# A change to a kernel

A Trainium2 kernel in raw Bass. Each change is traced through the code before it is run; then its result is given, and at the end why.

## The inputs

From the reference program:

~~~python
kernel_name = 'mk_gnn_ffn_d2_gnn_r8_f85f87'
~~~

The reference program's inputs, by name, type and shape:

~~~text
x: float32 [6250, 256]
src: int32 [200000]
dst: int32 [200000]
L0_gnn_W: float32 [256, 8, 32]
L0_gnn_att_src: float32 [8, 32]
L0_gnn_att_dst: float32 [8, 32]
L0_gnn_bias: float32 [256]
L0_ffn_gamma: float32 [256]
L0_ffn_beta: float32 [256]
L0_ffn_Wr: float32 [256, 8]
L0_ffn_br: float32 [8]
L0_ffn_W1: float32 [8, 256, 512]
L0_ffn_b1: float32 [8, 512]
L0_ffn_W2: float32 [8, 512, 256]
L0_ffn_b2: float32 [8, 256]
L1_gnn_W_f: float32 [128, 256]
L1_gnn_W_b: float32 [128, 256]
L1_gnn_bias_param: float32 [256]
L1_ffn_gate_w: float32 [256, 8]
L1_ffn_gate_b: float32 [8]
L1_ffn_w1: float32 [8, 256, 1024]
L1_ffn_b1: float32 [8, 1024]
L1_ffn_w2: float32 [8, 1024, 256]
L1_ffn_b2: float32 [8, 256]
~~~

## The kernel

This version passes the check below. Parts that the changes do not touch are left out, as marked.

~~~python
from contextlib import ExitStack
import concourse.bass as bass
from concourse import mybir
F32 = mybir.dt.float32
BF16 = mybir.dt.bfloat16
I32 = mybir.dt.int32
ALU = mybir.AluOpType
ACT = mybir.ActivationFunctionType
AX = mybir.AxisListType
P = 128
EPS = 1e-5
NEG_BIG = -1.0e38
CH = 16
# ... lines 14 to 20 left out
BLK = 256
# ... lines 22 to 26 left out
    def __init__(self, x, src, gat_W, w1, w2):
        self.N, self.D = x.shape
        self.E = src.shape[0]
        self.H = gat_W.shape[1]
        self.HD = gat_W.shape[2]
        self.NT = -(-self.N // P)
        self.TAIL = self.N - (self.NT - 1) * P
        self.NX1, self.F1 = w1.shape[0], w1.shape[2]
        self.NX2, self.F2 = w2.shape[0], w2.shape[2]
        self.CAP = -(-5 * self.N // (4 * self.NX2))
        self.CT = -(-self.CAP // P)
        self.HW = self.HD + 1
        self.W = self.H * self.HW + 1
        self.G1 = (2 * self.N + self.NX1 * (TOK1 - 1)) // TOK1
        self.G2 = self.NX2 * -(-self.CAP // TOK2)
        self.ROWS = self.NT * P
        self.BLOCKS = -(-self.E // BLK)
        self.BG = -(-(self.BLOCKS + 1) // P)
        self.PARTS = -(-self.E // P)
        self.PG = -(-self.PARTS // P)
        self.BATCH = -(-(self.BLOCKS + self.NT) // STEPS)
        self.SG = -(-(self.BATCH * STEPS + STEPS) // P)
        self.SUPER = 2 * -(-(self.PARTS + self.N) // (2 * P))
        assert self.ROWS > self.N and self.PG * P <= self.BG * P * (BLK // P)
        assert self.NT == GROUP * GROUP
        self.G1 += self.G1 % 2
        self.G2 += self.G2 % 2
        assert self.D == 2 * P and self.NT % GROUP == 0
class Core:
    def __init__(self, nc, ctx):
        self.nc, self.ctx = nc, ctx
        self.used = []
    def sem(self, name):
        self.used.append(self.nc.alloc_semaphore(name))
        return self.used[-1]
# ... lines 62 to 65 left out
    def sems(self, name, n):
        return [self.sem(f"{name}_{j}") for j in range(n)]
    def sb(self, ctx, name, shape, dt=F32):
        return ctx.enter_context(self.nc.sbuf_tensor(name, shape, dt))
    def ps(self, ctx, name, shape, dt=F32):
        return ctx.enter_context(self.nc.psum_tensor(name, shape, dt))
    def dram(self, name, shape, dt=F32):
        return self.nc.dram_tensor(name, shape, dt, kind="Internal").ap()
class Chain:
    def __init__(self, eng, sem, start=0):
        self.eng, self.sem, self.n = eng, sem, start
    def mark(self, ins):
        ins.then_inc(self.sem, 1)
        self.n = self.n + 1
    def link(self, ins):
        self.mark(ins)
        self.eng.wait_ge(self.sem, self.n)
# ... lines 83 to 85 left out
    def __init__(self, nc, engine, row, depth, lag, top):
        self.nc, self.engine, self.row, self.depth, self.lag, self.top = nc, engine, row, depth, lag, top
        self.at = {}
# ... lines 89 to 97 left out
def staged(eng, steps, stages, depth, tables=()):
    def tick(i, j):
        for s, stage in stages:
            back, slot = (0, j - s) if j >= s else (1, j - s + depth)
            if not isinstance(i, int):
                stage(i - back, slot, i * depth + (j - s), False)
            elif 0 <= i * depth + j - s < steps:
                stage(i - back, slot, i * depth + j - s, i == back)
    def fetch(i):
        for table in tables:
            table.fetch(i)
    rounds = steps // depth
    for i in range(2):
        fetch(i)
        for j in range(depth):
            tick(i, j)
    with eng.Fori(2, rounds) as i:
        fetch(i)
        for j in range(depth):
            tick(i, j)
    if any(lag for lag, _ in stages):
        fetch(rounds)
    for j in range(max(lag for lag, _ in stages)):
        tick(rounds, j)
# ... lines 122 to 125 left out
def setup(k, S, ins, C):
    nc = k.nc
    ld = k.sem("weights_loaded")
# ... lines 129 to 131 left out
    with ExitStack() as ctx:
# ... lines 133 to 138 left out
        pt = k.ps(ctx, "wfb_ps", [P, 4, P])
        block = ctx.enter_context(nc.Block())
        def row(v):
# ... lines 142 to 198 left out
def project_nodes(k, S, C, tag, x_res, rhs, n_out, out_sb, xn_all=None, load_x=None, affine=None, zeroed=(), xn_rows=None):
# ... lines 200 to 206 left out
    tp = k.sem(f"{tag}_rows_transposed")
# ... lines 208 to 213 left out
    with ExitStack() as ctx:
# ... lines 215 to 220 left out
        xn = k.sb(ctx, f"{tag}_xn", [P, GROUP, S.D])
        xT = k.sb(ctx, f"{tag}_xT", [P, GROUP, 2, P])
        pt = k.ps(ctx, f"{tag}_pt", [P, 2, 512])
# ... lines 224 to 228 left out
        def _(sp):
            if load_x is not None:
                sp.wait_ge(xl, 1)
                full, tail = rows_of(load_x, S)
                for g in range(S.NT // GROUP):
                    hi = min((g + 1) * GROUP, S.NT - 1)
# ... lines 235 to 330 left out
                def transpose(j):
                    pe.wait_ge(ln, g * ops + (head + (j + 1) * per_row))
                    if j >= 2:
                        pe.wait_ge(tc, g * GROUP + (j - 1))
                    for c in range(2):
                        last = pe.transpose(pt[:, j % 2, c * P:(c + 1) * P], xn[:, j, c * P:(c + 1) * P],
                                            C.ident[:, :])
                    last.then_inc(tp, 1)
# ... lines 339 to 354 left out
def store_gat_tables(k, S, C, pr, T):
# ... lines 356 to 358 left out
    with ExitStack() as ctx:
        rest = k.sb(ctx, "terms_rest", [P, S.NT, S.H])
        block = ctx.enter_context(nc.Block())
        @block.sync
        def _(sp):
            sp.wait_ge(ca, 3)
            for i in range(S.NT // GROUP):
                a, b = i * GROUP, (i + 1) * GROUP
                sp.dma_start(T.h[a * P:b * P, :].rearrange("(i p) d -> p i d", p=P), pr[:, a:b, 0:S.W]).then_inc(st, 16)
# ... lines 368 to 379 left out
def edge_lists(k, S, ins, T):
    nc = k.nc
    BG = S.BG
    full = S.E // (BLK * P)
    rest = S.BLOCKS - 1 - full * P
    tail = S.E - (S.BLOCKS - 1) * BLK
    assert full == BG - 1 and 0 < rest < P - 1 and 0 < tail < BLK
    pd = k.sem("edge_pads_written")
    ld = k.sem("edge_lists_loaded")
    ch = k.sem("edge_lists_chain")
    st = k.sem("edge_lists_stored")
    with ExitStack() as ctx:
# ... lines 392 to 400 left out
        hi = k.sb(ctx, "src_hi", [P, BG * BLK], BF16)
        lo = k.sb(ctx, "src_lo", [P, BG * BLK], BF16)
        block = ctx.enter_context(nc.Block())
        src, dst = ins["src"], ins["dst"]
        at = full * P * BLK
# ... lines 406 to 409 left out
        def _(pool):
            pool.memset(si[:, full, :], FAR_SRC).then_inc(pd, 1)
            pool.memset(di[:, full, :], FAR_DST).then_inc(pd, 1)
            pool.memset(di[0:1, 0, 0:1], -1).then_inc(pd, 1)
# ... lines 414 to 427 left out
        def _(sp):
            sp.wait_ge(pd, 3)
            for out, data in loads:
                sp.dma_start(out, data, allow_slow_non_contiguous=True).then_inc(ld, 16)
# ... lines 432 to 441 left out
            for n, out, data in stores:
                sp.wait_ge(ch, n)
                sp.dma_start(out, data).then_inc(st, 16)
            sp.wait_ge(st, 16 * len(stores))
        @block.vector
        def _(dve):
# ... lines 448 to 450 left out
            dve.wait_ge(pd, 3)
            dve.wait_ge(ld, 16 * len(loads))
# ... lines 453 to 461 left out
            c.mark(dve.scalar_tensor_tensor(out=flat(low), in0=flat(hi_i), scalar=-float(P), in1=flat(si),
                                            op0=ALU.mult, op1=ALU.add))
            c.mark(dve.scalar_tensor_tensor(out=val[:, :, :], in0=di[:, :, own], scalar=float(S.NT), in1=hi_i[:, :, :],
# ... lines 465 to 515 stand in the diff
    zr = k.sem("zeros_written")
    ch = k.sem("tables_chain")
    io = k.sem("tables_iota")
    rr = k.sem("step_rows_counted")
    bp = k.sem("step_rows_spread")
    bs = k.sem("step_blocks_ready")
# ... lines 522 to 528 left out
    bi = k.sem("unit_parts_ready")
    ub = k.sem("unit_first_spread")
    ws = k.sem("step_windows_stored")
    sg = k.sems("step_rows_gathered", SG)
    sd = k.sem("step_rows_local")
    sv = k.sem("step_rows_stored")
# ... lines 535 to 545 stand in the diff
        e0 = k.sb(ctx, "block_first_window", [1, NB], I32)
        e1 = k.sb(ctx, "block_last_window", [1, NB], I32)
        gf = k.sb(ctx, "window_first", [1, NB])
        gl_f = k.sb(ctx, "window_last", [1, NB])
        row = k.sb(ctx, "step_count_rows", [1, 2, NB])
# ... lines 551 to 558 left out
        sb = k.sb(ctx, "step_block", [P, SG])
# ... lines 560 to 568 left out
        pc = k.sb(ctx, "part_units_summed", [P, PG])
        pl = k.sb(ctx, "part_places", [P, PG], I32)
# ... lines 571 to 602 stand in the diff
            pieces = []
            if lo:
                pieces.append((out[0:1, lo:PG], bass.AP(tensor=dst.tensor, offset=first + lo * P, ap=[[PG * P, 1], [P, PG - lo], [1, 1]])[:, :, 0]))
                pieces.append((out[1:rows, :], bass.AP(tensor=dst.tensor, offset=first + PG * P, ap=[[PG * P, rows - 1], [P, PG], [1, 1]])[:, :, 0]))
# ... lines 607 to 616 left out
        def _(sp):
            ends = dst[0:(NB - 1) * BLK].rearrange("(a b e) -> a b e", a=1, e=BLK)
            last = dst[(NB - 1) * BLK:S.E].rearrange("(a e) -> a e", a=1)
            sp.dma_start(d0[:, 0:NB - 1], ends[:, :, 0], allow_slow_non_contiguous=True).then_inc(ld, 16)
            sp.dma_start(d1[:, 0:NB - 1], ends[:, :, BLK - 1], allow_slow_non_contiguous=True).then_inc(ld, 16)
            sp.dma_start(d0[:, NB - 1:NB], last[:, 0:1]).then_inc(ld, 16)
            sp.dma_start(d1[:, NB - 1:NB], last[:, S.E - (NB - 1) * BLK - 1:]).then_inc(ld, 16)
            sp.wait_ge(pd, 1)
            for out, data in part_loads:
# ... lines 626 to 632 stand in the diff
            sp.wait_ge(us, 16 * PG)
            sp.dma_start(us_r[:, :, :], T.steps[0:NQ * P, :].rearrange("(s p) c -> p s c", p=P),
                         allow_slow_non_contiguous=True).then_inc(ur, 16)
            for j in range(SG):
# ... lines 637 to 643 left out
                                 allow_slow_non_contiguous=True).then_inc(sv, 16)
                sp.wait_ge(xc, j + 1)
# ... lines 646 to 658 stand in the diff
            pool.memset(pe_i[:, 1, :], 1).then_inc(io, 1)
            pool.memset(pe_i[:, 2, :], 0).then_inc(io, 1)
            pool.wait_ge(io, 3)
            pool.memset(pe_i[0:1, 2, 0:1], -1).then_inc(pd, 1)
# ... lines 663 to 665 left out
            for j in range(PG):
                pool.indirect_dma_start(
                    out=T.steps[:, :], out_offset=bass.IndirectOffsetOnAxis(ap=pl[:, j:j + 1], axis=0),
                    in_=pv[:, j, :], in_offset=None).then_inc(us, 16)
            pool.wait_ge(bs, 1)
            for j in range(SG):
# ... lines 672 to 684 stand in the diff
            dve.memset(zero[:, :], 0.0).then_inc(zr, 1)
            c.mark(dve.memset(zrow[:, :], 0.0))
            c.mark(dve.memset(row[:, :, :], 0.0))
# ... lines 688 to 692 left out
            dve.wait_ge(pd, 1)
# ... lines 694 to 699 left out
            dve.nop(nofuse=True).then_inc(ut, 1)
            dve.wait_ge(ld, 64)
# ... lines 702 to 711 left out
            dve.nop(nofuse=True).then_inc(rr, 1)
# ... lines 713 to 715 left out
            dve.nop(nofuse=True).then_inc(ui, 1)
# ... lines 717 to 726 left out
            c.link(dve.tensor_tensor(sw[:, :], kn[:, 0:SG], ss[:, :], ALU.subtract))
            c.link(dve.tensor_scalar(sw[:, :], sw[:, :], float(S.NT - 1), None, ALU.min))
# ... lines 729 to 742 stand in the diff
                                              pg[:, A_COL:A_COL + 2 * NQ].rearrange("p (s c) -> p c s", c=2)[:, a, :], 0.0,
# ... lines 744 to 761 stand in the diff
            c.link(dve.tensor_scalar(w_i[:, :], w_i[:, :], P.bit_length() - 1, None, ALU.arith_shift_right))
            c.mark(dve.tensor_copy(C.swin[:, :], w_i[0:1, :]))
# ... lines 764 to 767 left out
        def _(pe):
# ... lines 769 to 775 left out
            for j in range(SG):
                pe.wait_ge(sg[j], 16)
                if j >= 1:
                    pe.wait_ge(xc, j)
# ... lines 780 to 813 stand in the diff
    NB = S.BATCH
    RING = 4
    FEATS = W - 1
# ... lines 817 to 824 left out
    li = k.sems("gat_sources_loaded", RING)
    lg = k.sems("gat_flags_loaded", RING)
    lt = k.sems("gat_targets_loaded", 2)
    ga = k.sems("gat_rows_gathered", RING)
# ... lines 829 to 833 left out
    vr = k.sem("gat_dst_terms_read")
# ... lines 835 to 838 left out
    cs = k.sem("gat_tile_carries_ready")
# ... lines 840 to 850 left out
    with ExitStack() as ctx:
# ... lines 852 to 885 left out
        def until(eng, sem, value):
            if not isinstance(value, int) or value > 0:
                eng.wait_ge(sem, value)
# ... lines 889 to 902 left out
        def _(sp):
            sp.dma_start(tab[:, :], T.window.rearrange("(b k) -> b k", b=1)).then_inc(wt, 16)
            def turn(n):
                sp.wait_ge(ot, n + 1)
                sp.nop(nofuse=True)
                until(sp, oc, n)
                sp.nop(nofuse=True)
                sp.dma_start_transpose(ob[:, :, :], oT[:, :, :].rearrange("p t e -> p (t e)")).then_inc(tr, 16)
            def slot(n, i, a):
# ... lines 912 to 918 left out
                sp.dma_start(idx[:, b, :], T.idx[bass.ds(n, 1), :, :].rearrange("a p t -> p (a t)")).then_inc(li[b], 16)
# ... lines 920 to 925 left out
                sp.dma_start(lst[:, b, :, :], T.least[:, bass.ds(n * TILES, TILES)].partition_broadcast(H)).then_inc(lg[b], 16)
# ... lines 927 to 933 left out
        def _(pool):
            pool.iota(sel_i[:, :], pattern=[[H, TILES]], base=0, channel_multiplier=-1).then_inc(io, 1)
            def slot(n, i, a):
# ... lines 937 to 942 left out
                for t in range(TILES):
                    pool.indirect_dma_start(
                        out=g[:, b, t, :], out_offset=None, in_=T.h[:, :],
                        in_offset=bass.IndirectOffsetOnAxis(ap=idx[:, b, t:t + 1], axis=0)).then_inc(ga[b], 16)
            rounds(pool, slot, 0)
        @block.scalar
        def _(act):
# ... lines 950 to 970 left out
            def onehots(n, a):
                b = a % RING
                if a >= RING:
                    act.wait_ge(sc, n * STEPS - STEPS * (RING - 1))
                act.wait_ge(tr, n * 16 + 16)
                nc.scalar.copy(o[:, b, :, :], ob[:, :, :]).then_inc(oc, 1)
# ... lines 977 to 1117 left out
        def _(pe):
# ... lines 1119 to 1122 left out
            def factors(j, a):
# ... lines 1124 to 1127 left out
                first = o[0:1, a % RING, 0, :]
# ... lines 1129 to 1197 left out
def gat_finish(k, S, C, acc, x_res, x_dram):
    nc = k.nc
    NT, H, HD, HW, D = S.NT, S.H, S.HD, S.HW, S.D
    NG = NT // GROUP
# ... lines 1202 to 1211 left out
        last = NG - 1
# ... lines 1213 to 1251 left out
        for at in range(0, flat.shape[1], ZCOLS):
# ... lines 1253 to 1256 left out
def gnn_split(k, S, C, T, z, x_res, zb3):
    nc = k.nc
    NG, W = S.NT // GROUP, S.D
# ... lines 1260 to 1300 left out
            def rest(out, data, n, g):
                dve.wait_ge(pc, 3 * g + n)
                dve.tensor_tensor(out[:, :, 0:P], data[:, :, 0:P], zf3[:, g % 2, :, n - 1, :], ALU.subtract)
                return dve.tensor_tensor(out[:, :, P:2 * P], data[:, :, P:2 * P], zb3[:, at(g), n - 1, :], ALU.subtract)
# ... lines 1305 to 1334 left out
def gnn_dense(k, S, C, T, z, x_res, zb3, acc):
    nc = k.nc
    NT, NQ, NC = S.NT, S.SUPER, CHUNKS
# ... lines 1338 to 1342 left out
    HITS = 2
    PAIRS = CHUNK * DUO // HITS
# ... lines 1345 to 1361 left out
    with ExitStack() as ctx:
# ... lines 1363 to 1375 left out
        py = k.ps(ctx, "back_ps", [P, 512])
# ... lines 1377 to 1396 left out
            def load(q):
                if q >= SLOTS:
                    sp.wait_ge(oh, NC // DUO * (q - SLOTS + 1))
                sp.dma_start(ct[:, q % SLOTS, :, :].rearrange("p a u -> p (a u)"), T.codes[q, :, :])\
                  .then_inc(cl[q % SLOTS], 16)
            def turn(q):
                sp.wait_ge(ae, NC * (q + 1))
                if q:
                    sp.wait_ge(te, 16 * q)
                if q >= SLOTS:
                    sp.wait_ge(yf, PARTS * ((q - SLOTS) // 2 + 1))
                sp.dma_start_transpose(AV[:, q % SLOTS, :].rearrange("p (h n) -> p h n", h=NT),
                                       AT[:, q % 2, :, :].rearrange("p h v -> p (h v)")).then_inc(te, 16)
# ... lines 1410 to 1416 left out
        def _(pool):
            pool.iota(i2_i[:, :], pattern=[[1, 2 * P]], base=0, channel_multiplier=0).then_inc(io, 1)
            for s in range(NQ):
# ... lines 1420 to 1422 left out
                pool.indirect_dma_start(
                    out=zfv[:, s % SLOTS, :], out_offset=None, in_=T.zf3[:, :],
                    in_offset=bass.IndirectOffsetOnAxis(ap=C.vnode[:, s:s + 1], axis=0)).then_inc(zg[r % 2], 16)
        @block.vector
        def _(dve):
# ... lines 1428 to 1433 left out
            def onehots(q, r, k, c):
                n = c // DUO % SLOTS
                if c == 0:
                    dve.wait_ge(cl[k % SLOTS], r * 16 + 16)
                until(dve, bu, q * NC + (c + DUO - DUO * SLOTS))
                at = slice(CHUNK * c, CHUNK * (c + DUO))
                for out, w, a in ((ol, P, 1), (oj, NT, 0)):
                    shape = [P, PAIRS, w, HITS]
                    last = dve.tensor_tensor(out[:, n, :, :, :],
                                             ct[:, k % SLOTS, a, at].rearrange("p (u t) -> p u t", t=HITS).unsqueeze(2)
                                             .to_broadcast(shape),
                                             io_b[:, 0:w, :].unsqueeze(1).to_broadcast(shape), ALU.is_equal)
                last.then_inc(oh, 1)
# ... lines 1447 to 1466 left out
            def sums(q, k, c):
                if c == 1 and 2 <= k <= NQ + 1:
                    add_back(q, k)
                if c % 2 and c <= 2 * HALF - 1 and 3 <= k <= NQ + 2:
                    add_front(q, k, c)
                if c == 2 * HALF and 1 <= k <= NQ:
                    sum_back(q, k)
# ... lines 1474 to 1496 left out
        def _(pe):
# ... lines 1498 to 1525 left out
            def front(q, r, k, c):
# ... lines 1527 to 1529 left out
                chunk, first = front_at(k, c)
# ... lines 1531 to 1549 left out
def gnn_finish(k, S, C, T, z, acc, x_res):
    nc = k.nc
    NT = S.NT
    PER = 4
    parts = [(a, min(a + PER, NT)) for a in range(0, NT, PER)]
    xl = k.sems("residual_loaded", NT // GROUP)
    tp = k.sem("front_turned")
# ... lines 1557 to 1559 left out
    with ExitStack() as ctx:
        yfT = z[:, :, :].rearrange("p n d -> p (n d)")[:, NT * P:2 * NT * P]
        y = k.sb(ctx, "front_scaled_sb", [P, 2, PER, P])
        pt = k.ps(ctx, "front_turn_ps", [P, 2, PER, P])
# ... lines 1564 to 1579 left out
        def _(dve):
            for n, (a, b) in enumerate(parts):
                shape = [P, b - a, P]
# ... lines 1583 to 1602 left out
def route(k, S, C, tag, tok, logits, bias, choices, n_exp, capacity, src_of, dst_of, weight, gtab):
    nc = k.nc
    NT, X = S.NT, n_exp
    groups = S.G1 if capacity is None else S.G2
# ... lines 1607 to 1615 left out
    RING = 4
    with ExitStack() as ctx:
# ... lines 1618 to 1636 left out
        gc = k.sb(ctx, f"{tag}_gcmp", [P, groups, X])
        gw = k.sb(ctx, f"{tag}_gw", [P, groups])
        sl_i = k.sb(ctx, f"{tag}_slot_int", [P, NT], I32)
        hi = k.sb(ctx, f"{tag}_slot_tile", [P, choices, NT])
        lo = k.sb(ctx, f"{tag}_slot_lane", [P, choices, NT])
# ... lines 1642 to 1649 left out
        pt = k.ps(ctx, f"{tag}_total_ps", [P, 512])
# ... lines 1651 to 1657 left out
        def _(dve):
# ... lines 1659 to 1670 left out
            if choices == 2:
# ... lines 1672 to 1678 left out
                dve.nop(nofuse=True).then_inc(ex, 1)
# ... lines 1680 to 1684 left out
            else:
                c.link(tt(pv[:, :, :], lg[:, :, :], wide(mx[:, 0, :]), ALU.subtract))
                dve.nop(nofuse=True).then_inc(ex, 1)
# ... lines 1688 to 1696 left out
            dve.nop(nofuse=True).then_inc(mr, 1)
# ... lines 1698 to 1747 left out
            dve.wait_ge(ou, choices * NT)
# ... lines 1749 to 1766 left out
        def _(pe):
# ... lines 1768 to 1770 left out
            pe.matmul(pt[:, 0:NT * X], C.ones[:, :], flat, start=True, stop=True).then_inc(rk, 1)
            for m in range(choices * NT):
# ... lines 1773 to 1779 stand in the diff
    D = S.D
    wl = k.sems(f"{tag}_weights_loaded", 2)
    xl = k.sems(f"{tag}_rows_loaded", 2)
    tp = k.sem(f"{tag}_rows_turned")
# ... lines 1784 to 1788 left out
    ys = k.sems(f"{tag}_out_stored", 2)
    with ExitStack() as ctx:
# ... lines 1791 to 1795 left out
        xT = k.sb(ctx, f"{tag}_rows_T", [P, 2, 2, tok])
        hT = k.sb(ctx, f"{tag}_hidden", [P, FC, tok])
        yo = k.sb(ctx, f"{tag}_out_rows", [P, 2, Q, D])
# ... lines 1799 to 1804 stand in the diff
            def load(i, b, t, first):
                e = expert_of(sp, t)
                if not first:
                    sp.wait_ge(yc, (t - 1) * Q)
                    sp.nop(nofuse=True)
                sp.dma_start(w1s[:, b, :, :], w1[bass.ds(e, 1), :, :].rearrange("a (c p) f -> p (a c) f", p=P)).then_inc(wl[b], 16)
# ... lines 1811 to 1817 stand in the diff
                if t >= 2:
                    pool.wait_ge(tp, 2 * (t - 1))
                for q in range(Q):
                    pool.indirect_dma_start(
                        out=xr[:, t % 2, q, :], out_offset=None, in_=xn[:, :],
                        in_offset=bass.IndirectOffsetOnAxis(ap=src_of[:, t * Q + q:t * Q + q + 1], axis=0)).then_inc(xl[t % 2], 16)
            def put(t):
                pool.wait_ge(yc, (t + 1) * Q)
                for q in range(Q):
                    pool.indirect_dma_start(
                        out=y[:, :], out_offset=bass.IndirectOffsetOnAxis(ap=dst_of[:, t * Q + q:t * Q + q + 1], axis=0),
                        in_=yo[:, t % 2, q, :], in_offset=None).then_inc(ys[t % 2], 16)
# ... lines 1830 to 1835 stand in the diff
                pool.wait_ge(ys[b], 16 * Q * (groups // 2))
        @block.tensor
        def _(pe):
            def turn(i, b, t, first):
                pe.wait_ge(xl[b], i * (16 * Q) + 16 * Q)
                if not (first and b == 0):
                    pe.wait_ge(tc, t * 2)
                for c in range(2):
                    for q in range(Q):
                        last = pe.transpose(px[:, c, q * P:(q + 1) * P], xr[:, b, q, c * P:(c + 1) * P], C.ident[:, :])
                    last.then_inc(tp, 1)
            def hidden(i, b, t, first):
# ... lines 1848 to 1856 left out
            def outs(i, b, t, first):
                pe.wait_ge(hc, t * FC + FC)
                for q in range(Q):
                    if not (first and b == 0 and q < 2):
                        pe.wait_ge(yc, t * Q + (q - 1))
                    for f in range(FC):
# ... lines 1863 to 1869 stand in the diff
                for f in range(FC):
                    act.wait_ge(hp, t * FC + (f + 1))
# ... lines 1872 to 1878 stand in the diff
                for c in range(2):
                    dve.wait_ge(tp, t * 2 + (c + 1))
                    if not first:
                        dve.wait_ge(hp, (t - 1) * FC)
                    dve.tensor_copy(xT[:, b, c, :], px[:, c, 0:tok]).then_inc(tc, 1)
            def outs(i, b, t, first):
                if not first:
                    dve.wait_ge(ys[b], i * (16 * Q))
# ... lines 1887 to 1893 stand in the diff
    parts = NT // GROUP
    gt = k.sems(f"{tag}_rows_taken", parts)
# ... lines 1896 to 1899 left out
    with ExitStack() as ctx:
# ... lines 1901 to 1906 left out
        def load(eng):
            for g in range(parts):
                for n in range(choices):
                    own = rows[n * S.ROWS:(n + 1) * S.ROWS, :].rearrange("(i p) d -> p i d", p=P)
                    at = slice(g * GROUP, (g + 1) * GROUP)
                    eng.dma_start(y[:, n, at, :], own[:, at, :]).then_inc(gt[g], 16)
        @block.vector
        def _(dve):
            c = Chain(dve, ch)
            shape = [P, GROUP, D]
            if guard:
                c.link(dve.memset(lim[:, :], 0.0))
            for g in range(parts):
                at = slice(g * GROUP, (g + 1) * GROUP)
                for n in range(choices):
                    dve.wait_ge(wd, g * choices + n + 1)
# ... lines 1923 to 1929 left out
                    ins = dve.tensor_tensor(x_res[:, at, :], x_res[:, at, :], v, ALU.add)
                    if n == choices - 1:
                        ins.then_inc(dn, 1)
# ... lines 1933 to 1935 left out
        def _(act):
            for g in range(parts):
                act.wait_ge(gt[g], 16 * choices)
# ... lines 1939 to 1966 left out
def gnn_moe_kernel(nc, ins, out):
    S = Shapes(ins["x"], ins["src"], ins["L0_gnn_W"], ins["L0_ffn_W1"], ins["L1_ffn_w1"])
    NT, D, H = S.NT, S.D, S.H
    with ExitStack() as top:
        k = Core(nc, top)
        C, T = Namespace(), Namespace()
        C.ident = k.sb(top, "ident", [P, P])
        C.ones = k.sb(top, "ones", [P, P])
        C.iota = k.sb(top, "iota", [P, P])
        C.upper = k.sb(top, "upper", [P, P])
        C.lower = k.sb(top, "lower", [P, P])
        C.wiota = k.sb(top, "wiota", [P, NT])
        C.eps = k.sb(top, "eps", [P, 1])
        C.one = k.sb(top, "one", [P, 1])
        C.waug = k.sb(top, "w_aug", [P, 2, D + 2 * H])
        C.wfb = k.sb(top, "w_fb", [P, 2, D])
        C.wr = k.sb(top, "w_router", [P, 2, S.NX1])
        C.wg = k.sb(top, "w_gate", [P, 2, S.NX2])
        C.br = k.sb(top, "b_router", [P, S.NX1])
        C.bg = k.sb(top, "b_gate", [P, S.NX2])
        C.gat_bias = k.sb(top, "gat_bias", [P, D])
        C.gnn_bias = k.sb(top, "gnn_bias", [P, D])
        C.gamma = k.sb(top, "gamma", [P, D])
        C.beta = k.sb(top, "beta", [P, D])
        C.in_deg = k.sb(top, "in_deg", [P, NT])
        C.out_deg = k.sb(top, "out_deg", [P, NT])
# ... lines 1993 to 1998 stand in the diff
        T.zf3 = k.dram("zf_piece_rows", [NT * P, 3 * P], BF16)
        T.gnn = k.dram("gnn_part_rows", [S.BG * P * SUB, 2 * P])
        T.gat = k.dram("gat_block_rows", [S.BG * P, 4 * BLK])
        T.idx = k.dram("gat_batch_sources", [S.SG * P // STEPS, P, TILES], I32)
        T.local = k.dram("gat_step_targets", [S.SG * P, BLK], BF16)
        T.flags = k.dram("gat_tile_flags", [S.SG * P * SUB, 2 * P])
        T.least = k.dram("gat_tile_least", [2, S.SG * P * SUB])
        T.window = k.dram("gat_step_windows", [S.SG * P], I32)
        T.hi = k.dram("source_his", [P, S.BG * BLK], BF16)
        T.lo = k.dram("source_los", [P, S.BG * BLK], BF16)
        T.steps = k.dram("unit_steps", [(S.SUPER + 1) * P, 2])
        T.codes = k.dram("unit_codes", [S.SUPER, P, 2 * P], BF16)
        T.xn = k.dram("normal_rows", [S.ROWS, D])
        T.y1 = k.dram("moe1_rows_out", [2 * S.ROWS + S.G1 * TOK1, D])
        T.y2 = k.dram("moe2_rows_out", [S.ROWS + S.G2 * TOK2, D])
# ... lines 2014 to 2020 left out
        with ExitStack() as gat:
            C.adst = k.sb(gat, "a_dst_pieces", [P, NT, 3 * H], BF16)
            with ExitStack() as ctx:
                x0 = k.sb(ctx, "x_in", [P, NT, D])
                pr = k.sb(ctx, "gat_products", [P, NT, D + 2 * H])
                project_nodes(k, S, C, "gat", x0, C.waug, D + 2 * H, pr, load_x=ins["x"], zeroed=[T.y1[0:2 * S.ROWS, :], T.y2[0:S.ROWS, :]])
                store_gat_tables(k, S, C, pr, T)
# ... lines 2028 to 2034 stand in the diff
                weight = k.sb(ctx, f"{tag}_weight", [P, choices, NT])
                gtab = k.sb(ctx, f"{tag}_group_expert", [1, groups], I32)
                with ExitStack() as inner:
                    xn = k.sb(inner, f"{tag}_xn_all", [P, NT, D])
                    logits = k.sb(inner, f"{tag}_raw_logits", [P, NT, X])
                    project_nodes(k, S, C, tag, x_res, rhs, X, logits, xn_all=xn, affine=affine, xn_rows=T.xn)
                    route(k, S, C, tag, tok, logits, bias, choices, X, capacity, src_of, dst_of, weight, gtab)
                per = groups // X
                if capacity is None:
                    def expert_of(eng, t):
                        return eng.value_load(gtab[0:1, bass.ds(t, 1)], min_val=0, max_val=X - 1)
                else:
# ... lines 2047 to 2056 stand in the diff
            project_nodes(k, S, C, "gnn", x_res, C.wfb, D, z)
            gnn_split(k, S, C, T, z, x_res, zb3)
            acc = k.sb(ctx, "back_acc", [P, NT + 1, P])
            gnn_dense(k, S, C, T, z, x_res, zb3, acc)
# ... lines 2061 to 2067 stand in the diff
        "L1_ffn_b2"]
def kernel(**inputs):
    import numpy as np
# ... lines 2071 to 2073 left out
    arrays, ins = {}, {}
    for name in _INS:
        a = np.ascontiguousarray(inputs[name])
        arrays["in_" + name] = a
        ins[name] = nc.dram_tensor("in_" + name, a.shape, mybir.dt.from_np(a.dtype), kind="ExternalInput").ap()
    shape = inputs["x"].shape
# ... lines 2080 to 2083 left out
~~~

## The check

Each version is built for the chip and then run in the instruction-level simulator with its race detector on. The run must end, and the outputs must be finite and agree with the reference within bounds. A version can fail by a data race, a semaphore race, a deadlock, NaN or inf, wrong values, a read of memory that it has not written, or a refusal by the build. The simulator fills memory that was never written with NaN and refuses most reads of bytes that still belong to an earlier tile. The race detector takes semaphore waits and drains, with what follows from them, as order. Queue order serves between TensorE's matmuls and transposes, except in the row-tile case below; on another engine it does not order a compute instruction's write after an earlier compute instruction's read, whatever the distance. It also counts as data races, when nothing orders them, two engines on one PSUM bank and 32-partition quadrant, reads included; two matmuls from different row tiles of one tiling mode into one bank and quadrant; and two Pool instructions in which different Q7 cores both read or both write the same 16 partitions, the cores being counted from each operand's start partition. A wait on an engine's compute instruction covers its earlier compute instructions. Most reads of SBUF or PSUM bytes last written under another tensor's name are refused, padding included.

## Change 1, to the kernel above

~~~diff
--- before.py
+++ after.py
@@ -465,51 +465,119 @@
                                             op0=ALU.mult, op1=ALU.add))
             dve.tensor_scalar(flat(fs), flat(fs), NEG_BIG, None, ALU.mult)
             c.mark(dve.tensor_scalar(flat(fe), flat(fe), NEG_BIG, None, ALU.mult))
-class SourceCount:
-    def __init__(self, k, S, C, T, ctx, out):
-        self.S, self.C, self.T, self.out = S, C, T, out
+class DenseTables:
+    def __init__(self, k, S, C, T, ctx):
+        self.nc, self.S, self.C, self.T = k.nc, S, C, T
         self.steps = S.BG * BLK // CH
+        self.extra = 3
+        assert self.steps == 2 * S.G1 and S.SUPER == S.G1 + 2 * self.extra
         self.ld = k.sem("count_lists_loaded")
         self.tb = k.sem("count_table_ready")
         self.co = k.sem("count_onehots_ready")
         self.cu = k.sem("count_onehots_used")
+        self.rg = k.sems("part_rows_gathered", 2)
+        self.cr = k.sem("codes_local")
+        self.tp = k.sem("codes_turned")
+        self.tc = k.sem("codes_copied")
+        self.cs = k.sems("codes_stored", 2)
         self.hi = k.sb(ctx, "count_hi", [P, S.BG * BLK], BF16)
         self.lo = k.sb(ctx, "count_lo", [P, S.BG * BLK], BF16)
         self.io = k.sb(ctx, "count_iota", [P, P, 2], BF16)
         self.ohl = k.sb(ctx, "count_onehot_lo", [P, 2, CH // 2, P, 2], BF16)
         self.ohh = k.sb(ctx, "count_onehot_hi", [P, 2, CH // 2, S.NT, 2], BF16)
-    def load(self, eng):
-        eng.dma_start(self.hi[:, :], self.T.hi[:, :]).then_inc(self.ld, 16)
-        eng.dma_start(self.lo[:, :], self.T.lo[:, :]).then_inc(self.ld, 16)
+        self.vr = k.sb(ctx, "part_rows", [P, 2, 2, P])
+        self.row = k.sb(ctx, "codes_out", [P, 2, 2 * P], BF16)
+        self.pd = k.ps(ctx, "source_counts_ps", [P, 512])
+        self.pt = k.ps(ctx, "codes_ps", [P, 512])
+    def codes_of(self, i, b, t):
+        if isinstance(t, int):
+            return [(n, n % 2, n // 2) for n in (range(4 * t, 4 * t + 4) if t < 2 else [t + 2 * self.extra])]
+        return [(t + 2 * self.extra, b, i + self.extra)]
+    def load(self, sp):
+        sp.dma_start(self.hi[:, :], self.T.hi[:, :]).then_inc(self.ld, 16)
+        sp.dma_start(self.lo[:, :], self.T.lo[:, :]).then_inc(self.ld, 16)
+    def store(self, sp):
+        def stage(i, b, t, first):
+            for n, m, r in self.codes_of(i, b, t):
+                sp.wait_ge(self.tc, n + 1)
+                sp.nop(nofuse=True)
+                sp.dma_start(self.T.codes[bass.ds(n, 1), :, :].rearrange("a p c -> p (a c)"), self.row[:, m, :])\
+                  .then_inc(self.cs[m], 16)
+        return stage
+    def stored(self, sp):
+        for m in range(2):
+            sp.wait_ge(self.cs[m], 16 * (self.S.SUPER // 2))
+    def gather(self, pool, t):
+        for n, m, r in self.codes_of(0, 0, t):
+            if n >= 2:
+                pool.wait_ge(self.tp, n - 1)
+            pool.indirect_dma_start(
+                out=self.vr[:, m, :, :].rearrange("p a e -> p (a e)"), out_offset=None, in_=self.T.gnn[:, :],
+                in_offset=bass.IndirectOffsetOnAxis(ap=self.C.vpart[:, n:n + 1], axis=0)).then_inc(self.rg[m], 16)
     def table(self, dve):
         dve.tensor_copy(self.io[:, :, :], self.C.iota[:, :].unsqueeze(2).to_broadcast([P, P, 2])).then_inc(self.tb, 1)
         dve.wait_ge(self.tb, 1)
         dve.wait_ge(self.ld, 32)
-    def onehots(self, dve, t):
-        if t >= 2:
-            dve.wait_ge(self.cu, t - 1)
-        at = slice(t * CH, (t + 1) * CH)
+    def onehots(self, dve, n, j):
+        if not isinstance(n, int) or n >= 2:
+            dve.wait_ge(self.cu, n - 1)
         for out, data, w in ((self.ohl, self.lo, P), (self.ohh, self.hi, self.S.NT)):
             shape = [P, CH // 2, w, 2]
-            last = dve.tensor_tensor(out[:, t % 2, :, :, :],
-                                     data[:, at].rearrange("p (u t) -> p u t", t=2).unsqueeze(2).to_broadcast(shape),
+            last = dve.tensor_tensor(out[:, j, :, :, :],
+                                     data[:, bass.ds(n * CH, CH)].rearrange("p (u t) -> p u t", t=2).unsqueeze(2).to_broadcast(shape),
                                      self.io[:, 0:w, :].unsqueeze(1).to_broadcast(shape), ALU.is_equal)
         last.then_inc(self.co, 1)
-    def sums(self, pe, pd, t):
-        pe.wait_ge(self.co, t + 1)
-        for j in range(CH):
-            last = pe.matmul(pd, self.ohl[:, t % 2, j // 2, :, j % 2], self.ohh[:, t % 2, j // 2, :, j % 2],
-                             start=t == 0 and j == 0, stop=t == self.steps - 1 and j == CH - 1)
+    def compare(self, dve):
+        def stage(i, b, t, first):
+            if not isinstance(t, int) or t >= 1:
+                for j in range(2):
+                    self.onehots(dve, t * 2 + (j - 2), j)
+            for n, m, r in self.codes_of(i, b, t):
+                dve.wait_ge(self.rg[m], r * 16 + 16)
+                dve.tensor_scalar(self.vr[:, m, 0, :], self.vr[:, m, 0, :], self.C.vcode[:, bass.ds(n, 1)], None,
+                                  ALU.subtract).then_inc(self.cr, 1)
+        return stage
+    def sums(self, pe, n, j):
+        pe.wait_ge(self.co, n + 1)
+        for c in range(CH):
+            last = pe.matmul(self.pd[:, 0:self.S.NT], self.ohl[:, j, c // 2, :, c % 2], self.ohh[:, j, c // 2, :, c % 2],
+                             start=isinstance(n, int) and n == 0 and c == 0,
+                             stop=isinstance(n, int) and n == self.steps - 1 and c == CH - 1)
         last.then_inc(self.cu, 1)
-    def keep(self, dve, pd):
+    def turn(self, pe):
+        def stage(i, b, t, first):
+            if not isinstance(t, int) or t >= 1:
+                for j in range(2):
+                    self.sums(pe, t * 2 + (j - 2), j)
+            for n, m, r in self.codes_of(i, b, t):
+                pe.wait_ge(self.cr, n + 1)
+                if not isinstance(n, int) or n >= 1:
+                    pe.wait_ge(self.tc, n)
+                for a in range(2):
+                    last = pe.transpose(self.pt[:, a * P:(a + 1) * P], self.vr[:, m, a, :], self.C.ident[:, :])
+                last.then_inc(self.tp, 1)
+        return stage
+    def copy(self, act):
+        def stage(i, b, t, first):
+            for n, m, r in self.codes_of(i, b, t):
+                act.wait_ge(self.tp, n + 1)
+                if not isinstance(n, int) or n >= 2:
+                    act.wait_ge(self.cs[m], r * 16)
+                self.nc.scalar.copy(self.row[:, m, :], self.pt[:, 0:2 * P]).then_inc(self.tc, 1)
+        return stage
+    def rest(self, dve, pe):
+        for eng, step in ((dve, self.onehots), (pe, self.sums)):
+            if eng is not None:
+                for j in range(2):
+                    step(eng, self.steps - 2 + j, j)
+    def keep(self, dve):
         dve.wait_ge(self.cu, self.steps)
-        return dve.tensor_scalar(self.out[:, :], pd, 1.0, None, ALU.add)
+        dve.tensor_scalar(self.C.in_deg[:, :], self.pd[:, 0:self.S.NT], 1.0, None, ALU.add)
 def edge_tables(k, S, C, ins, T):
     nc = k.nc
     NB, NQ, SG = S.BLOCKS, S.SUPER, S.SG
     PB, PG, W = S.PARTS, S.PG, S.NT
     GS = P // STEPS
-    RING = 16
     ld = k.sem("block_ends_loaded")
     ul = k.sem("part_ends_loaded")
     pd = k.sem("part_pads_written")
@@ -535,11 +603,6 @@
     xp = k.sem("step_sources_turned")
     xc = k.sem("step_sources_copied")
     xs = k.sem("step_sources_stored")
-    rg = k.sems("part_rows_gathered", RING)
-    cr = k.sem("codes_local")
-    tp = k.sem("codes_turned")
-    tc = k.sem("codes_copied")
-    cs = k.sem("codes_stored")
     with ExitStack() as ctx:
         d0 = k.sb(ctx, "block_first", [1, NB], I32)
         d1 = k.sb(ctx, "block_last", [1, NB], I32)
@@ -571,32 +634,21 @@
         us_r = k.sb(ctx, "unit_steps_rows", [P, NQ, 2])
         uf = k.sb(ctx, "unit_column_sums", [P, 2, NQ + 1])
         ug = k.sb(ctx, "unit_sums", [P, 2, NQ])
-        bk_i = k.sb(ctx, "unit_part_int", [P, NQ], I32)
-        gc = k.sb(ctx, "unit_node_code", [P, NQ])
         w_i = k.sb(ctx, "super_window_int", [P, NQ], I32)
         w_f = k.sb(ctx, "super_window_f", [P, NQ])
         sr = k.sb(ctx, "step_rows", [P, SG, 4, SUB, P])
         sl = k.sb(ctx, "step_local", [P, SG, BLK], BF16)
         lm = k.sb(ctx, "step_least", [P, SG, 2, SUB])
         sx = k.sb(ctx, "step_sources", [P, SG, P, SUB], I32)
-        vr = k.sb(ctx, "part_rows", [P, RING, 2, P])
-        co = k.sb(ctx, "codes_out", [P, NQ, 2 * P], BF16)
-        count = SourceCount(k, S, C, T, ctx, C.in_deg)
         pw = k.ps(ctx, "step_rows_ps", [P, 4, 512])
         pg = k.ps(ctx, "unit_sums_ps", [P, 512])
         px = k.ps(ctx, "step_sources_ps", [P, SUB, P])
-        pt = k.ps(ctx, "codes_ps", [P, 2, 512])
         block = ctx.enter_context(nc.Block())
         dst = ins["dst"]
         half = -(-NB // 2)
         cuts = [(a, min(a + half, NB)) for a in (0, half)]
         A_OFF, A_SUM, A_COL, A_WIN = 0, 8, 8 + 2 * NQ, 8 + 4 * NQ
         assert A_WIN + NQ <= 512
-        early = 2 * SG
-        late = count.steps - early
-        def counted(m):
-            return range(2 * m, 2 * m + 2) if m < SG else \
-                range(early + (m - SG) * late // NQ, early + (m - SG + 1) * late // NQ)
         def ends_of(first, n, out):
             rows, rest = n // PG, n % PG
             lo = -(-max(-first, 0) // P)
@@ -626,7 +678,6 @@
                 sp.dma_start(out, data, allow_slow_non_contiguous=True).then_inc(ul, 16)
             sp.wait_ge(zr, 1)
             sp.dma_start(T.steps.rearrange("(p f) c -> p (f c)", p=P), zero[:, :]).then_inc(zd, 16)
-            count.load(sp)
             sp.wait_ge(bs, 1)
             sp.dma_start(T.window.rearrange("(j p) -> p j", p=P), sw_i[:, :],
                          allow_slow_non_contiguous=True).then_inc(ws, 16)
@@ -646,13 +697,9 @@
                 for m in range(GS):
                     sp.dma_start(T.idx[j * GS + m, :, :],
                                  sx[:, j, m * STEPS:(m + 1) * STEPS, :].rearrange("p k t -> p (k t)")).then_inc(xs, 16)
-            for s in range(NQ):
-                sp.wait_ge(tc, s + 1)
-                sp.dma_start(T.codes[s, :, :], co[:, s, :]).then_inc(cs, 16)
             sp.wait_ge(ws, 16)
             sp.wait_ge(sv, 16 * 5 * SG)
             sp.wait_ge(xs, 16 * GS * SG)
-            sp.wait_ge(cs, 16 * NQ)
         @block.gpsimd
         def _(pool):
             pool.memset(pe_i[:, 0, :], -5).then_inc(io, 1)
@@ -672,13 +719,6 @@
                 pool.indirect_dma_start(
                     out=sr[:, j, :, :, :].rearrange("p a t e -> p (a t e)"), out_offset=None, in_=T.gat[:, :],
                     in_offset=bass.IndirectOffsetOnAxis(ap=sb_i[:, j:j + 1], axis=0)).then_inc(sg[j], 16)
-            pool.wait_ge(bi, 1)
-            for s in range(NQ):
-                if s >= RING:
-                    pool.wait_ge(tp, s - RING + 1)
-                pool.indirect_dma_start(
-                    out=vr[:, s % RING, :, :].rearrange("p a e -> p (a e)"), out_offset=None, in_=T.gnn[:, :],
-                    in_offset=bass.IndirectOffsetOnAxis(ap=bk_i[:, s:s + 1], axis=0)).then_inc(rg[s % RING], 16)
         @block.vector
         def _(dve):
             c = Chain(dve, ch)
@@ -729,14 +769,11 @@
             c.mark(dve.tensor_copy(sw_i[:, :], sw[:, :]))
             c.link(dve.tensor_scalar(s0[:, :], sw[:, :], float(P), None, ALU.mult))
             dve.nop(nofuse=True).then_inc(bs, 1)
-            count.table(dve)
             for j in range(SG):
                 dve.wait_ge(sg[j], 16)
                 c.mark(dve.tensor_reduce(lm[:, j, :, :], sr[:, j, 2:4, :, :], AX.X, ALU.min))
                 dve.tensor_scalar(sl[:, j, :], sr[:, j, 1, :, :].rearrange("p t e -> p (t e)"), s0[:, j:j + 1], None,
                                   ALU.subtract).then_inc(sd, 1)
-                for t in counted(j):
-                    count.onehots(dve, t)
             dve.wait_ge(uc, 1)
             for a in range(2):
                 c.link(dve.tensor_tensor_scan(uf[:, a, 1:NQ + 1], zero[:, 0:NQ],
@@ -744,18 +781,11 @@
                                               ALU.add, ALU.add))
             c.link(dve.tensor_tensor(ug[:, :, :], pg[:, A_SUM:A_SUM + 2 * NQ].rearrange("p (s c) -> p c s", c=2),
                                      uf[:, :, 0:NQ], ALU.add))
-            c.link(dve.tensor_scalar(bk_i[:, :], ug[:, 0, :], 1.0, None, ALU.subtract))
+            c.mark(dve.tensor_scalar(C.vpart[:, :], ug[:, 0, :], 1.0, None, ALU.subtract))
             c.link(dve.tensor_tensor(ug[:, 1, :], kn[:, :], ug[:, 1, :], ALU.subtract))
             c.link(dve.tensor_scalar(ug[:, 1, :], ug[:, 1, :], float(S.ROWS - 1), None, ALU.min))
-            c.link(dve.tensor_scalar(gc[:, :], ug[:, 1, :], float(W), None, ALU.mult))
+            c.link(dve.tensor_scalar(C.vcode[:, :], ug[:, 1, :], float(W), None, ALU.mult))
             dve.nop(nofuse=True).then_inc(bi, 1)
-            for s in range(NQ):
-                dve.wait_ge(rg[s % RING], 16 * (s // RING + 1))
-                dve.tensor_scalar(vr[:, s % RING, 0, :], vr[:, s % RING, 0, :], gc[:, s:s + 1], None,
-                                  ALU.subtract).then_inc(cr, 1)
-                for t in counted(SG + s):
-                    count.onehots(dve, t)
-            c.mark(count.keep(dve, pw[:, 0, 0:S.NT]))
             dve.wait_ge(ub, 1)
             c.mark(dve.tensor_copy(C.vnode[:, :], ug[:, 1, :]))
             c.link(dve.tensor_copy(w_i[:, :], pg[:, A_WIN:A_WIN + NQ]))
@@ -780,34 +810,19 @@
                 for t in range(SUB):
                     last = pe.transpose(px[:, t, :], sr[:, j, 0, t, :], C.ident[:, :])
                 last.then_inc(xp, 1)
-                if j == 0:
-                    pe.wait_ge(bs, 1)
-                for t in counted(j):
-                    count.sums(pe, pw[:, 0, 0:S.NT], t)
             pe.wait_ge(ur, 16)
             steps = us_r[:, :, :].rearrange("p s c -> p (s c)")
             pe.wait_ge(ui, 1)
             pe.matmul(pg[:, A_SUM:A_SUM + 2 * NQ], C.upper[:, :], steps, start=True, stop=False)
             pe.matmul(pg[:, A_SUM:A_SUM + 2 * NQ], C.ident[:, :], steps, start=False, stop=True)
             pe.matmul(pg[:, A_COL:A_COL + 2 * NQ], C.ones[:, :], steps, start=True, stop=True).then_inc(uc, 1)
-            for s in range(NQ):
-                pe.wait_ge(cr, s + 1)
-                if s >= 2:
-                    pe.wait_ge(tc, s - 1)
-                for a in range(2):
-                    last = pe.transpose(pt[:, s % 2, a * P:(a + 1) * P], vr[:, s % RING, a, :], C.ident[:, :])
-                last.then_inc(tp, 1)
-                for t in counted(SG + s):
-                    count.sums(pe, pw[:, 0, 0:S.NT], t)
+            pe.wait_ge(bi, 1)
             pe.matmul(pg[:, A_WIN:A_WIN + NQ], C.ones[0:1, :], ug[0:1, 1, :], start=True, stop=True).then_inc(ub, 1)
         @block.scalar
         def _(act):
             for j in range(SG):
                 act.wait_ge(xp, j + 1)
                 nc.scalar.copy(sx[:, j, :, :].rearrange("p k t -> p t k"), px[:, :, :]).then_inc(xc, 1)
-            for s in range(NQ):
-                act.wait_ge(tp, s + 1)
-                nc.scalar.copy(co[:, s, :], pt[:, s % 2, 0:2 * P]).then_inc(tc, 1)
 def gat_edges(k, S, C, T, acc):
     nc = k.nc
     H, HD, HW, W, NT = S.H, S.HD, S.HW, S.W, S.NT
@@ -1773,7 +1788,7 @@
                 pe.wait_ge(oh, m + 1)
                 pe.matmul(pi[:, :], ol[:, m % RING, :], ot[:, m % RING, :], start=m == 0,
                           stop=m == choices * NT - 1).then_inc(ou, 1)
-def experts(k, S, C, tag, tok, groups, F, func, xn, y, src_of, dst_of, w1, b1, w2, b2, expert_of):
+def experts(k, S, C, tag, tok, groups, F, func, xn, y, src_of, dst_of, w1, b1, w2, b2, expert_of, tables):
     nc = k.nc
     FC = F // P
     Q = tok // P
@@ -1799,6 +1814,7 @@
         px = k.ps(ctx, f"{tag}_turn_ps", [P, 2, 512])
         ph = k.ps(ctx, f"{tag}_hidden_ps", [P, 2, 512])
         py = k.ps(ctx, f"{tag}_out_ps", [P, 2, 512])
+        side = DenseTables(k, S, C, tables, ctx) if tables is not None else None
         block = ctx.enter_context(nc.Block())
         @block.sync
         def _(sp):
@@ -1811,7 +1827,12 @@
                 sp.dma_start(b1s[:, b, :], b1[bass.ds(e, 1), :].rearrange("a (p c) -> p (a c)", p=P)).then_inc(wl[b], 16)
                 sp.dma_start(w2s[:, b, :, :], w2[bass.ds(e, 1), :, :].rearrange("a (p c) d -> p (a c) d", p=P)).then_inc(wl[b], 16)
                 sp.dma_start(b2s[:, b, :], b2[bass.ds(e, 1), :].rearrange("a d -> (a d)").partition_broadcast(P)).then_inc(wl[b], 16)
-            staged(sp, groups, [(0, load)], 2)
+            if side is None:
+                staged(sp, groups, [(0, load)], 2)
+            else:
+                side.load(sp)
+                staged(sp, groups, [(0, load), (2, side.store(sp))], 2)
+                side.stored(sp)
         @block.gpsimd
         def _(pool):
             def take(t):
@@ -1830,6 +1851,8 @@
             for t in range(groups + 2):
                 if t < groups:
                     take(t)
+                if side is not None and 1 <= t <= groups:
+                    side.gather(pool, t - 1)
                 if t >= 2:
                     put(t - 2)
             for b in range(2):
@@ -1863,7 +1886,11 @@
                         last = pe.matmul(py[:, q % 2, 0:D], hT[:, f, q * P:(q + 1) * P], w2s[:, b, f, :],
                                          start=f == 0, stop=f == FC - 1)
                     last.then_inc(yp, 1)
-            staged(pe, groups, [(1, hidden), (0, turn), (1, outs)], 2)
+            if side is None:
+                staged(pe, groups, [(1, hidden), (0, turn), (1, outs)], 2)
+            else:
+                staged(pe, groups, [(1, hidden), (0, turn), (1, outs), (1, side.turn(pe))], 2)
+                side.rest(None, pe)
         @block.scalar
         def _(act):
             def hidden(i, b, t, first):
@@ -1872,7 +1899,10 @@
                     if f == 0 and not (first and b == 0):
                         act.wait_ge(yp, t * Q)
                     nc.scalar.activation(hT[:, f, :], ph[:, f % 2, 0:tok], func, bias=b1s[:, b, f:f + 1]).then_inc(hc, 1)
-            staged(act, groups, [(0, hidden)], 2)
+            if side is None:
+                staged(act, groups, [(0, hidden)], 2)
+            else:
+                staged(act, groups, [(1, side.copy(act)), (0, hidden)], 2)
         @block.vector
         def _(dve):
             def turned(i, b, t, first):
@@ -1887,7 +1917,13 @@
                 for q in range(Q):
                     dve.wait_ge(yp, t * Q + (q + 1))
                     dve.tensor_tensor(yo[:, b, q, :], py[:, q % 2, 0:D], b2s[:, b, :], ALU.add).then_inc(yc, 1)
-            staged(dve, groups, [(0, turned), (1, outs)], 2)
+            if side is None:
+                staged(dve, groups, [(0, turned), (1, outs)], 2)
+            else:
+                side.table(dve)
+                staged(dve, groups, [(0, turned), (1, outs), (0, side.compare(dve))], 2)
+                side.rest(dve, None)
+                side.keep(dve)
 def combine(k, S, tag, choices, weight, rows, x_res, guard, out):
     nc = k.nc
     NT, D = S.NT, S.D
@@ -1993,6 +2029,8 @@
         C.dinv = k.sb(top, "inv_root_degrees", [P, 2, NT])
         C.vnode = k.sb(top, "vrow_nodes", [P, S.SUPER], I32)
         C.vlocal = k.sb(top, "vrow_local", [P, S.SUPER])
+        C.vpart = k.sb(top, "vrow_part", [P, S.SUPER], I32)
+        C.vcode = k.sb(top, "vrow_node_code", [P, S.SUPER])
         C.swin = k.sb(top, "super_window", [1, S.SUPER], I32)
         T.h = k.dram("h_rows", [NT * P, S.W])
         T.x = k.dram("residual_rows", [NT * P, D])
@@ -2028,7 +2066,7 @@
             gat_edges(k, S, C, T, acc)
         gat_finish(k, S, C, acc, x_res, ins["x"])
         k.recycle()
-        def moe(tag, tok, rhs, bias, choices, X, capacity, affine, groups, F, func, y, w, guard, store):
+        def moe(tag, tok, rhs, bias, choices, X, capacity, affine, groups, F, func, y, w, guard, store, tables):
             with ExitStack() as ctx:
                 src_of = k.sb(ctx, f"{tag}_slot_source", [P, groups * tok // P], I32)
                 dst_of = k.sb(ctx, f"{tag}_slot_target", [P, groups * tok // P], I32)
@@ -2047,10 +2085,10 @@
                     def expert_of(eng, t):
                         assert per == 2
                         return t // 2
-                experts(k, S, C, tag, tok, groups, F, func, T.xn, y, src_of, dst_of, *w, expert_of)
+                experts(k, S, C, tag, tok, groups, F, func, T.xn, y, src_of, dst_of, *w, expert_of, tables)
                 combine(k, S, tag, choices, weight, y, x_res, guard, store)
         moe("moe1", TOK1, C.wr, C.br, 2, S.NX1, None, (C.gamma, C.beta), S.G1, S.F1, ACT.Gelu, T.y1,
-            (ins["L0_ffn_W1"], ins["L0_ffn_b1"], ins["L0_ffn_W2"], ins["L0_ffn_b2"]), False, None)
+            (ins["L0_ffn_W1"], ins["L0_ffn_b1"], ins["L0_ffn_W2"], ins["L0_ffn_b2"]), False, None, T)
         with ExitStack() as ctx:
             z = k.sb(ctx, "gnn_z", [P, NT, D])
             zb3 = k.sb(ctx, "zb_pieces", [P, NT, 3, P], BF16)
@@ -2061,7 +2099,7 @@
             gnn_finish(k, S, C, T, z, acc, x_res)
         k.recycle()
         moe("moe2", TOK2, C.wg, C.bg, 1, S.NX2, S.CAP, None, S.G2, S.F2, ACT.Relu, T.y2,
-            (ins["L1_ffn_w1"], ins["L1_ffn_b1"], ins["L1_ffn_w2"], ins["L1_ffn_b2"]), True, out)
+            (ins["L1_ffn_w1"], ins["L1_ffn_b1"], ins["L1_ffn_w2"], ins["L1_ffn_b2"]), True, out, None)
 _INS = ["x", "src", "dst", "L0_gnn_W", "L0_gnn_att_src", "L0_gnn_att_dst", "L0_gnn_bias", "L0_ffn_gamma",
         "L0_ffn_beta", "L0_ffn_Wr", "L0_ffn_br", "L0_ffn_W1", "L0_ffn_b1", "L0_ffn_W2", "L0_ffn_b2", "L1_gnn_W_f",
         "L1_gnn_W_b", "L1_gnn_bias_param", "L1_ffn_gate_w", "L1_ffn_gate_b", "L1_ffn_w1", "L1_ffn_b1", "L1_ffn_w2",
~~~

### Trace

1. The hunks, in order.
 - `SourceCount` becomes `DenseTables`: semaphores `ld tb co cu rg[2] cr tp tc cs[2]`, SBUF `hi lo io ohl ohh vr row`, and PSUM `pd` and `pt` of one bank each.
 - `edge_tables` loses the counting, the part gather, the code subtraction, turn, copy and store, plus `pt`, `vr`, `co`, `bk_i`, `gc`. PE loses `wait_ge(bs, 1)` and gains `wait_ge(bi, 1)`.
 - `C.vpart` and `C.vcode` are new top-level tensors.
 - `experts` gets `tables`. SP, Pool, PE, ACT and DVE each get side stages when it is given.
 - moe1 passes `T`, moe2 passes `None`.

2. `edge_tables`, values. `vpart` is only marked, but the next `link` waits for the higher chain count. `vcode` is linked before the `bi` nop. PE waits `bi`, so `ug[0:1, 1, :]` is final and DVE's reads of bank `pg` (scan, sum) are over when A_WIN is written. DVE reads A_WIN after `ub`. This is ordered.

3. Did the removed `pe.wait_ge(bs, 1)` protect anything else? PE waits `sg[j]`, and Pool issues those gathers only after its own `wait_ge(bs, 1)`. So `sg[0]` implies `bs`. Closed by the gather order.

4. PSUM in moe1: `px` 2, `ph` 2, `py` 2, `pd` 1, `pt` 1, which makes exactly 8 banks. `edge_tables` falls from 8. The new SBUF is `ohl` 8192 B, `vr` 2048 B, `row` 1024 B and `io` 512 B, plus lists of BG*512 B each and `ohh` of NT*64 B. This is modest beside the removed `co` and 16-slot `vr`; the whole total cannot be formed.

5. Index coverage. Let G = G1, an even number, with SUPER = G+6 and steps = 2G. `codes_of` gives t=0: n 0..3; t=1: n 4..7; t=2: n 8; t=G-1: n G+5 = SUPER-1. In the loop t=2i+b, so n=2i+b+6, slot b, r=i+3 = n//2. For a lagged stage `staged` passes `i - back`, so the identity stays true. The store has lag 2, and the tail ticks j=0,1 reach t=G-2 and G-1. `stored` waits 16*SUPER/2 on each semaphore, which matches.

6. Counting coverage. t=1 does n=0,1; t=G-1 does 2G-4 and 2G-3; `rest` does 2G-2 and 2G-1. `start` is true only at n=0, c=0, traced in the Python prologue; `stop` only in `rest`. `pd` has its own bank, so no other start flag clears its bits; the Trainium skill's PSUM page states that clearing covers only the bank written. `keep` waits `cu >= 2G`. The slot is `j` = n%2, and DVE's wait `cu >= n-1` means sums n-2 are done. `io` is read after `tb`, `hi` and `lo` after `ld >= 32`.

7. Part buffers. Gather n waits `tp >= n-1`, so PE has turned n-2 out of `vr[m]`. DVE waits `rg[m] >= 16r+16`; the next gather on that semaphore comes only after this one's turn, so increments of two DMAs cannot mix. PE waits `cr >= n+1` and `tc >= n` before writing `pt`, so ACT has left the bank. ACT waits `cs[m] >= 16r` before rewriting `row[m]`: n=2 waits 16, n=8 waits 64, which are the stores of n-2. SP waits `tc >= n+1`.

8. Deadlock at the first trip? DVE at t=0: turned(0), then compare(0) for n=0..3. Gather 2 needs side `tp >= 1`, and PE's side.turn(0) stands after hidden(0), turn(1), outs(0). hidden(0) has turned(0) and ACT hidden(0). turn(1) needs `tc >= 2`, given by turned(0). outs(0) for q<2 has no `yc` wait. So side.turn(0) starts. n=0: tp=1; ACT copies n=0; n=1: `tc >= 1`, tp=2; gathers 2 and 3 go out and compare(0) ends.

9. ACT copy n=2 needs `cs[0] >= 16`. SP's store(0) stands behind load(2), which waits `yc >= Q`. DVE is past compare(0), so turned(1) and outs(0) run and give it. Store 0 completes, and ACT continues through n=3.

10. Second burst. compare(1) needs gathers 4..7. Gather 6 needs tp>=5, so side.turn(1), behind hidden(1), turn(2), outs(1). Pool issued take(2) before gather(1). outs(1) waits `yc >= Q` at q=1, already given for Q=2. n=5 needs tc>=5, from ACT n=4, whose `cs[0] >= 32` is store 2. Gather 7 needs tp>=6, which n=5 gives. DVE finishes compare(1) without ACT n=6. outs(1) then gives `yc = 2Q`, load(3) passes, store(1) releases ACT n=6 at `cs[0] >= 48`.

11. What if Q exceeds 2? Then outs(0) at q=2 waits `yc >= 1`, which DVE gives only after compare(0), itself waiting on side.turn(0): a cycle. TOK1 is in a left-out line. The asserts relating G1, BG, SUPER and NT admit 256 rows (for instance NT=49, BG=7, G1=56, SUPER=62, eight experts), and there Q=2. The printed lines do not establish Q>2, so this stays a residual risk.

12. Steady trip, t=4. compare(4) does onehots 6 and 7 with cu>=5,6, from sums 4 and 5 in side.turn(3), and n=10. Gather 10 needs tp>=9, from side.turn(2). ACT copy(4) needs store 8, which SP issues at tick 4 after load(4) with `yc >= 3Q`, from outs(2). No edge points forward. At the tail, `rest` on DVE needs cu from side.turn(G-1), whose inputs are all produced before it.

13. Legality. Pool touches only SBUF and DRAM; PE writes fp32 PSUM; ACT reads PSUM and writes bf16 in SBUF; DVE reads `pd` and writes SBUF. The register-held slices `data[:, bass.ds(n * CH, CH)]` and `vcode[:, bass.ds(n, 1)]` start on element boundaries. Copy is in every activation set, so Gelu is unaffected.

14. Consumers. `T.codes` is read in `gnn_dense`, after moe1. `in_deg` is now ready only after moe1; its readers are in left-out lines, and the degrees belong to the GNN layer that follows. `T.gnn`, `T.hi` and `T.lo` stay as DRAM tensors. `tables` follows `expert_of` in both call and signature.

15. Weighing: no race or wrong index was found. The cycle that Q>2 would make is the main residual risk, then a build limit on register-held operands. The riskiest new access is the gather into the two-slot `vr`, closed by `pool.wait_ge(self.tp, n - 1)`. The forecast is a pass.

Verdict before the run: it passes the check (chance of passing: 77 in 100).

### Result

The version passed the check. It also gave the right result on a Trainium2 chip.

## Why change 1 passed

A near version deadlocked:

~~~text
DeadlockException: Deadlock detected!
simulate(): machine quiescent with 14 timeline(s) still parked — deadlock:
  Core 0: ACT waits for SP, SP waits for ACT.
  The program has branches, so an instruction said to be still to come may never run.
  Core 0: ACT is stuck at I-7783 (TensorCopy, kernel.py:566): codes_stored_0 (Sem137) is 48 and must be >= 64. SP I-6143 (DMACopy, kernel.py:504) would add 16, but comes 2 instructions after I-6136, where SP is stuck; 1 more instruction would add to it.
[cut]
~~~

From that version to this one:

~~~diff
--- before.py
+++ after.py
@@ -492,5 +492,5 @@
     def codes_of(self, i, b, t):
         if isinstance(t, int):
-            return [(n, n % 2, n // 2) for n in (range(3 * t, 3 * t + 3) if t < self.extra else [t + 2 * self.extra])]
+            return [(n, n % 2, n // 2) for n in (range(4 * t, 4 * t + 4) if t < 2 else [t + 2 * self.extra])]
         return [(t + 2 * self.extra, b, i + self.extra)]
     def load(self, sp):
~~~

The likeliest place to break is the join between the Python prologue and the register loop, for codes stored two steps late. `staged` unrolls i=0 and 1, ticks 0 to 3. A stage with lag 2 therefore reaches only t=0 and 1 with an integer before the loop. At `eng.Fori(2, rounds)`, j=0, it gets t=2 in a register, and `codes_of` returns the single code t+6=8.

In this version the integer branch gives 0..3 and 4..7 for `t < 2`, and the single code 8 for t=2. Both forms agree, and SP stores every code once.

The near version gave 0..2, 3..5 and 6..8 for t=0, 1, 2. ACT, with lag 1, handled t=2 in the prologue, where it had 6, 7 and 8 to copy, and stopped before 8. SP took t=2 in the loop and went from 5 to 8, so stores 6 and 7 did not exist.

For n=8, ACT waits `cs[0]` at r*16=64, while stores 0, 2, 4 give the 48 in the message. SP waits `self.tc` at 9, likely the wait two instructions before its DMA, which only ACT's copy of 8 can give.

The rule comes from `staged` and `codes_of`; the message confirms it.

The trace in hindsight. The forecast was right. Step 5 decided it: it lists t=2 as n 8, puts t+6 in the loop and notes lag 2 for the store. It did not say that lag 2 makes t=2 the store's first register trip, the point where the near version broke; step 12 comes closest, placing store 8 at SP tick 4.

Recounted: n=8 waits 64 after stores 0, 2, 4, 6; n=6 waits 48; n=10 waits 80; onehots 6 and 7 wait cu at 5 and 6.

Step 11 rested on the left-out `TOK1`. The completed run settles that doubt, since Q above 2 would close its cycle. The passing version therefore lacks that fault. The space total left open in step 4 is settled by the build.

To carry over. When a software pipeline treats early steps specially in Python and later ones by a register formula, check for each stage, with its own lag, that the last special step comes before the first step which that stage takes in the loop.
